# A change to a kernel

A Trainium2 kernel in raw Bass. Each change is traced through the code before it is run; then its result is given, and at the end why.

## The inputs

The reference program's inputs, by name, type and shape:

~~~text
x: float32 [3125, 256]
src: int32 [53125]
dst: int32 [53125]
edge_weight1: float32 [53125, 1]
node_vec1: float32 [3125, 1]
L0_gnn_att_w1: float32 [513, 256]
L0_gnn_att_b1: float32 [256]
L0_gnn_att_w2: float32 [256, 1]
L0_gnn_att_b2: float32 [1]
L0_gnn_mlp_w1: float32 [256, 256]
L0_gnn_mlp_b1: float32 [256]
L0_gnn_mlp_w2: float32 [256, 256]
L0_gnn_mlp_b2: float32 [256]
~~~

## The kernel

This version passes the check below. Parts that the changes do not touch are left out, as marked.

~~~python
import concourse.bass as bass
from concourse import mybir
from contextlib import ExitStack
def hyperbolic_gnn_layer(nc, x, src, dst, dist, att_w1, att_b1, att_w2, att_b2,
                         mlp_w1, mlp_b1, mlp_w2, mlp_b2, out):
    fp32 = mybir.dt.float32
    bf16 = mybir.dt.bfloat16
    i32 = mybir.dt.int32
    ALU = mybir.AluOpType
    ACT = mybir.ActivationFunctionType
    AX = mybir.AxisListType
    N, D = x.shape
    E = src.shape[0]
    P = 128
    NP = 125
    NB = N // NP
    EC = E // NP
    PAIR = 2 * P
    TG = 16
    PG = TG // 2
    LAG = 12
    NPAIR = (E + NB * (PAIR - 1)) // PAIR
    NG = -(-NPAIR // PG)
    assert NB * NP == N and EC * NP == E and NG % 2 == 1
    NPAIR = NG * PG
    J = 2 * NPAIR
    EPS = 1e-7
    SELF_MAX = -1.0000001
    MAGIC = 12582912.0
    NQ = -(-NB // 4)
    CHAIN = 11
    CHAIN_A = 6
    SC = 19
    MOVED = 160
    HOT = 4
    assert MOVED % HOT == 0
    SCATTERS = (EC - MOVED) // SC
    SC_LEFT = EC - MOVED - SCATTERS * SC
    LOW = 64
    WORD = 4096
    assert N < WORD
    ROOT50 = 50.0 ** 0.5
    sorted_dram = nc.dram_tensor("sorted_edges", (P * J, 2), fp32).ap()
    node_dram = nc.dram_tensor("node_rows", (N, 2 * D), fp32).ap()
    ctx = ExitStack()
    with ctx:
        def sb(name, shape, dt=fp32):
            return ctx.enter_context(nc.sbuf_tensor(name, shape, dt))
        def pb(name, shape, dt=fp32):
            return ctx.enter_context(nc.psum_tensor(name, shape, dt))
        def sem(name):
            return ctx.enter_context(nc.semaphore(name))
        parts = [sb(f"node_part{k}", [P, NB, 2 * D], bf16) for k in range(3)]
        sums = sb("sums", [P, NB, D])
        gathered = sb("gathered", [P, PG, 2, 2 * D])
        tangents = sb("tangents", [P, 2, TG, D])
        recs = sb("recs", [P, J + 6, 4])
        dist_parts = sb("dist_parts", [P, J + 6, 3], bf16)
        onehot = sb("onehot", [P, 2 * TG, P], bf16)
        onehot_t = sb("onehot_t", [P, 2, 2, P], bf16)
        weighted = sb("weighted", [P, 2, 2, P])
# ... lines 62 to 70 left out
        before = sb("before", [P, P])
# ... lines 72 to 78 left out
        neg0 = sb("neg0", [P, 2, 2])
        mink = sb("mink", [P, TG])
        xy = sb("xy", [P, 2, TG])
        uu = sb("uu", [P, 2, TG])
        logit = sb("logit", [P, 2, TG])
        wt = [sb(f"wt{k}", [P, TG]) for k in range(13)]
        weight = sb("weight", [P, 2, TG])
        small = sb("small", [P, 24, NB])
        counts = sb("counts", [P, NB])
# ... lines 88 to 91 left out
        def col(k):
            return sort[0:NP, k * EC:(k + 1) * EC]
# ... lines 94 to 111 left out
        tile_hot = flat_recs[:, J:J + HOT * J // 2].bitcast(bf16).rearrange("p (a j) -> p a j", a=HOT)
        slot_hot = onehot[:, 0:HOT, :]
        slot_val = onehot[:, HOT:7 * HOT, :].rearrange("p (a k) m -> p a k m", a=HOT)
        raw = sort[:, 0:2 * J].rearrange("p (j c) -> p j c", c=2)
        word = sort[:, 2 * J:3 * J]
# ... lines 117 to 123 left out
        hT = hidden[:, :, :, :].rearrange("p a i d -> p a (i d)")
        spare = onehot[:, :, :].rearrange("p t n -> p (t n)").bitcast(fp32)
        pf, rest = (spare[:, 2 * k * D:2 * (k + 1) * D].rearrange("p (a d) -> p a d", a=2) for k in range(2))
        w1c = spare[:, 4 * D:5 * D]
        b1row = spare[:, 5 * D:6 * D]
        w1c_parts = onehot[:, :, :].rearrange("p t n -> p (t n)")[:, 12 * D:15 * D].rearrange("p (k d) -> p k d", k=3)
        rest_d = hidden[:, :, :, :].rearrange("p a k d -> p (a k d)")[:, 0:J + 6]
        pair_iota = sb("pair_iota", [1, NPAIR])
        pair_acc = sb("pair_acc", [1, NPAIR])
        slot_idx = sb("slot_idx", [P, 2, SC], i32)
        slot_rec = sb("slot_rec", [P, 2, SC, 2])
        def quad_buffers(k):
            flat = parts[1][:, :, :].rearrange("p b d -> p (b d)").bitcast(fp32)
            return [flat[:, i * 1024:(i + 1) * 1024].rearrange("p (c n) -> p c n", c=2)
                    for i in range(2 * k, 2 * k + 2)]
        sumT, hidT = quad_buffers(0), quad_buffers(1)
        self_tangents = parts[0][0:NP, :, :].rearrange("p b d -> p (b d)").bitcast(fp32) \
            .rearrange("p (b d) -> p b d", d=D)
        mw1, mw2 = (parts[2][:, 4 * k:4 * k + 2, :].rearrange("p b d -> p (b d)").bitcast(fp32)
                    .rearrange("p (c d) -> p c d", c=2)[:, :, 0:D] for k in range(2))
        def quad(q):
            return range(4 * q, min(NB, 4 * q + 4))
        CHUNKS = (range(0, 10), range(10, 18), range(18, NB))
        def order(chunk):
            return [b for even in chunk[::2] for b in (even + 1, even) if b < chunk.stop]
        h_ps, z_ps, turn_ps, agg_ps = ([pb(f"{name}_ps{k}", [P, 2 * D]) for k in range(2)]
                                       for name in ("h", "z", "turn", "agg"))
        at_ps = [t[:, 0:P].bitcast(bf16) for t in turn_ps]
        def two(bank):
            return bank[:, :].rearrange("p (k d) -> p k d", k=2)
        s = {}
        for name in (
                "edges_in", "weights_in", "x_in", "mlp_in",
                "consts_ready", "pool_step", "pool_turn", "defaults", "w1_zeroed", "w1c_split", "table_zeros", "table_tails",
                "fill_out", "vec", "counted", "count_ps", "sort_done", "slot_filled",
                "scattered0", "scattered1", "recs_in", "tile_iota",
                "terms_ready", "hots_built", "hots_scaled", "hots_used", "recs_ready", "sort_over", "sums_zero", "base_done",
                "x_summed", "x_squared", "x_centred", "var_ready", "std_ready", "rstd_ready", "h_ready", "sq_setup", "theta_ready", "root_ready",
                "log_arg", "log_ready", "coef_ready", "ht_ps", "ht_sb", "pq_ps", "pf_ready",
                "part0", "rest_ready", "part1", "part2", "q_ready", "h_out", "q_out",
                "buckets_ready", "idx_ready", *(f"gath{j}" for j in range(PG)), "onehots", "at_ready",
                "at_copied", "expanded", "silu_done", "neg_done", "mink_done", "xy_done",
                "u_ready", "sq_done", "dot_done", "w_vec", "w_act", "weighted_ready",
                "agg_summed", "agg_added", "h_back", "x_back", "tail_agg", "self_u", "self_sq",
                "tail_ask", "tail_say", "t_ps", "t_sb", "m1_ps", "m1_sb", "m2_ps",
                "o_ready", "o_dot", "h_used", "o_sq", "y_begin", "y_scaled", "y_even", "y_ready", "y_sq", "out_ready", "out_done"):
            s[name] = sem(name)
        def wait(eng, name, value):
            if not (isinstance(value, int) and value <= 0):
                eng.wait_ge(s[name], value)
        block = ctx.enter_context(nc.Block())
        def groups(eng, body):
            for g in range(3):
                body((0, g))
            with eng.Fori(1, (NG - 1) // 2) as i:
                body((i, 1))
                body((i, 2))
        def at(g, per, plus):
            i, o = g
            return per * o + plus if isinstance(i, int) else i * (2 * per) + (per * o + plus)
        def pair(g, j, n):
            return (g[0], g[1] + (j + n) // PG), (j + n) % PG
        def there(g):
            return not (isinstance(g[0], int) and g[1] < 0)
        def pairs_left(per_pair, lag):
            for n in range(lag):
                per_pair(*pair((0, NG - 1), PG - lag, n))
        @block.sync
        def _(sp):
            for a, d in ((src, src_i), (dst, dst_i), (dist, dist_in)):
                sp.dma_start(d, a.rearrange("(p t) -> p t", p=NP)).then_inc(s["edges_in"], 16)
            sp.dma_start(xin, x.rearrange("(b l) d -> l b d", l=NP)).then_inc(s["x_in"], 16)
            for half in range(2):
                sp.dma_start(w1[:, :, half * D:(half + 1) * D],
                             att_w1[half * D:(half + 1) * D, :].rearrange("(c p) d -> p c d", p=P)) \
                    .then_inc(s["weights_in"], 16)
            for a, d in ((att_w1[2 * D:2 * D + 1, :], w1c), (att_b1[None, :], b1row),
                         (att_w2.rearrange("d o -> o d"), w2row), (mlp_b2[None, :], mb2row)):
                sp.dma_start(d[:, :], a.broadcast_to((P, D))).then_inc(s["weights_in"], 16)
            for c in range(2):
                sp.dma_start(mb1col[:, c:c + 1], mlp_b1[c * P:(c + 1) * P][:, None]).then_inc(s["weights_in"], 16)
            sp.dma_start(b2col[:, :], att_b2[None, :].broadcast_to((P, 1))).then_inc(s["weights_in"], 16)
            sp.wait_ge(s["defaults"], 1)
            sp.dma_start(sorted_dram.rearrange("(p j) c -> p (j c)", p=P),
                         flat_recs[:, 0:2 * J]).then_inc(s["fill_out"], 16)
            for k in range(3):
                sp.dma_start(parts[k][NP:P, :, 0:D],
                             flat_recs[NP:P, None, J * 3:J * 3 + D // 2].bitcast(bf16).broadcast_to((P - NP, NB, D))) \
                    .then_inc(s["table_zeros"], 16)
            sp.wait_ge(s["w1c_split"], 1)
            for k in range(3):
                sp.dma_start(parts[k][NP:P, :, D:2 * D],
                             w1c_parts[NP:P, k, None, :].broadcast_to((P - NP, NB, D))).then_inc(s["table_tails"], 16)
            rows = node_dram.rearrange("(b l) d -> l b d", l=NP)
            sp.wait_ge(s["h_ready"], NB)
            sp.dma_start(rows[:, :, 0:D], h).then_inc(s["h_out"], 16)
            sp.wait_ge(s["q_ready"], NB)
            sp.dma_start(rows[:, :, D:2 * D], xin).then_inc(s["q_out"], 16)
            for slot in range(2):
                sp.wait_ge(s[f"scattered{slot}"],
                           16 * (SC * ((SCATTERS + 1 - slot) // 2) + (SC_LEFT if SCATTERS % 2 == slot else 0)))
            sp.wait_ge(s["hots_built"], 4 * MOVED)
            sp.wait_ge(s["hots_scaled"], 4 * MOVED)
            sp.dma_start(raw.rearrange("p j c -> p (j c)"),
                         sorted_dram.rearrange("(p j) c -> p (j c)", p=P)).then_inc(s["recs_in"], 16)
            sp.wait_ge(s["expanded"], NPAIR)
            sp.wait_ge(s["u_ready"], J)
            sp.dma_start(h, rows[:, :, 0:D]).then_inc(s["h_back"], 16)
            for a, d in ((mlp_w1, mw1), (mlp_w2, mw2)):
                sp.dma_start(d, a.rearrange("(c p) d -> p c d", p=P)).then_inc(s["mlp_in"], 16)
            sp.wait_ge(s["agg_summed"], NPAIR)
            sp.wait_ge(s["sq_done"], J)
            sp.dma_start(xin, x.rearrange("(b l) d -> l b d", l=NP)).then_inc(s["x_back"], 16)
            for n, chunk in enumerate(CHUNKS):
                sp.wait_ge(s["out_ready"], n + 1)
                sp.dma_start(out[chunk.start * NP:chunk.stop * NP, :].rearrange("(b l) d -> l b d", l=NP),
                             xin[:, chunk.start:chunk.stop, :]).then_inc(s["out_done"], 16)
            sp.wait_ge(s["out_done"], 16 * len(CHUNKS))
        @block.gpsimd
        def _(pool):
            n = [0]
            def step(ins):
                n[0] += 1
                ins.then_inc(s["pool_step"], 1)
                pool.wait_ge(s["pool_step"], n[0])
            g = nc.gpsimd
            step(g.memset(recs[:, :, :], 0.0))
            pool.nop().then_inc(s["defaults"], 1)
            step(g.memset(ones[:, :], 1.0))
            step(g.affine_select(out=ident[:, :], in_=ones[:, :], compare_op=ALU.is_equal, fill=0.0, base=0,
# ... lines 254 to 260 left out
                        allow_small_or_imprecise_dtypes=True))
            step(g.tensor_copy(iota_b[:, :], iota_f[:, :]))
            pool.nop().then_inc(s["consts_ready"], 1)
            pool.wait_ge(s["weights_in"], 16 * 9)
            g.memset(w1[0:1, 0, :], 0.0).then_inc(s["w1_zeroed"], 1)
            pool.wait_ge(s["sort_done"], 1)
            pool.wait_ge(s["fill_out"], 16)
            pool.wait_ge(s["table_zeros"], 48)
            g.iota(tile_iota, pattern=[[1, J]], base=0, channel_multiplier=0,
                   allow_small_or_imprecise_dtypes=True).then_inc(s["tile_iota"], 1)
            def scatter(i, slot, first_use, count, cols=SC):
                base = i * (2 * SC) + slot * SC
                if not first_use:
                    pool.wait_ge(s[f"scattered{slot}"], count * (16 * SC))
                g.tensor_copy(slot_idx[0:NP, slot, 0:cols], row_i[:, bass.ds(base, cols)]).then_inc(s["slot_filled"], 1)
                g.tensor_copy(slot_rec[0:NP, slot, 0:cols, :], rec_src[:, bass.ds(base, cols), :]).then_inc(s["slot_filled"], 1)
                pool.wait_ge(s["slot_filled"], i * 4 + 2 * slot + 2)
                pool.nop().then_inc(s["pool_turn"], 1)
                for c in range(cols):
                    g.indirect_dma_start(sorted_dram,
                                         bass.IndirectOffsetOnAxis(ap=slot_idx[0:NP, slot, c:c + 1], axis=0),
                                         slot_rec[0:NP, slot, c, :], None).then_inc(s[f"scattered{slot}"], 16)
            steps = SCATTERS
            scatter(0, 0, True, 0)
            scatter(0, 1, True, 0)
            with pool.Fori(1, steps // 2) as i:
                scatter(i, 0, False, i)
                scatter(i, 1, False, i)
            if steps % 2:
                scatter(steps // 2, 0, False, steps // 2)
            if SC_LEFT:
                scatter(steps // 2, steps % 2, False, steps // 2, SC_LEFT)
            pool.wait_ge(s["recs_ready"], 1)
            pool.wait_ge(s["h_out"], 16)
            pool.wait_ge(s["q_out"], 16)
            pool.wait_ge(s["part2"], NB)
            pool.wait_ge(s["sq_setup"], NB)
            pool.wait_ge(s["h_used"], 1)
            dst_of = recs[:, :, 1].bitcast(i32)
            def gather(gr):
                for j in range(PG):
                    wait(pool, "expanded", at(gr, PG, j + 1 - PG))
                    wait(pool, "u_ready", at(gr, TG, 2 * j + 2 - TG))
                    g.tensor_copy(idx_now[:, j, :], dst_of[:, bass.ds(at(gr, TG, 2 * j), 2)]) \
                        .then_inc(s["idx_ready"], 1)
                    pool.wait_ge(s["idx_ready"], at(gr, PG, j + 1))
                    pool.nop().then_inc(s["pool_turn"], 1)
                    for k in range(2):
                        g.indirect_dma_start(gathered[:, j, k, :], None, node_dram,
                                             bass.IndirectOffsetOnAxis(ap=idx_now[:, j, k:k + 1], axis=0)) \
                            .then_inc(s[f"gath{j}"], 16)
            groups(pool, gather)
        @block.tensor
        def _(pe):
            t = nc.tensor
            pe.wait_ge(s["consts_ready"], 1)
            pe.wait_ge(s["counted"], 1)
            t.matmul(agg_ps[0][0:NP, 0:NB], before[0:NP, 0:NP], counts[0:NP, :], start=True, stop=True)
            t.matmul(agg_ps[1][:, 0:NB], ones[0:NP, :], counts[0:NP, :], start=True, stop=True).then_inc(s["count_ps"], 1)
            pe.wait_ge(s["weights_in"], 16 * 9)
            pe.wait_ge(s["h_ready"], NB)
            pe.wait_ge(s["w1_zeroed"], 1)
            def turn(b):
                wait(pe, "ht_sb", b - 1)
                for c in range(2):
                    last = t.transpose(turn_ps[b % 2][:, c * NP:(c + 1) * NP], h[:, b, c * P:(c + 1) * P],
                                       ident[0:NP, 0:NP])
                last.then_inc(s["ht_ps"], 1)
            def move_column(c, slot, first=False, last=False):
                pe.wait_ge(s["hots_built"], c * 4 + 4)
                pe.wait_ge(s["hots_scaled"], c * 4 + 4)
                for k in range(6):
                    ins = t.matmul(agg_ps[k // 3][:, 0:J], slot_val[0:NP, slot, k, :], tile_hot[0:NP, slot, :],
                                   start=(first and k % 3 == 0), stop=(last and k % 3 == 2))
                ins.then_inc(s["hots_used"], 1)
            turn(0)
            for b in range(NB):
                if b + 1 < NB:
                    turn(b + 1)
                pe.wait_ge(s["ht_sb"], b + 1)
                wait(pe, "pf_ready", b - 1)
                wait(pe, "q_ready", b - 1)
                for bank, half in ((z_ps, 0), (h_ps, 1)):
                    for c in range(2):
                        last = t.matmul(bank[b % 2][0:NP, 0:D], hT[:, b % 2, c * NP:(c + 1) * NP],
                                        w1[:, c, half * D:(half + 1) * D], start=(c == 0), stop=(c == 1))
                last.then_inc(s["pq_ps"], 1)
            for slot in range(HOT):
                move_column(slot, slot, first=(slot == 0))
            with pe.Fori(1, MOVED // HOT - 1) as i:
                for slot in range(HOT):
                    move_column(i * HOT + slot, slot)
            for slot in range(HOT):
                move_column(MOVED - HOT + slot, slot, last=(slot == HOT - 1))
            bucket = [t.alloc_register(f"pe_bucket{j}") for j in range(2)]
            pe.wait_ge(s["buckets_ready"], 1)
            pe.wait_ge(s["part2"], NB)
            pe.wait_ge(s["table_zeros"], 48)
            pe.wait_ge(s["table_tails"], 48)
            pe.wait_ge(s["sq_setup"], NB)
            def turn_onehots(gr, j):
                slot, ring = j % 2, (gr[1] % 2) * TG + 2 * j
                wait(pe, "onehots", at(gr, 3 * PG, 3 * j + 3))
                wait(pe, "at_copied", at(gr, PG, j - 1))
                for k in range(2):
                    last = t.transpose(at_ps[slot][:, k * P:(k + 1) * P], onehot[:, ring + k, :], ident_b[:, :])
                last.then_inc(s["at_ready"], 1)
            def load_bucket(gr, j):
                t.reg_load(bucket[j % 2], bucket_of[0:1, bass.ds(at(gr, PG, j), 1)])
            def expand(gr, j):
                slot = j % 2
                b = t.snap(bucket[slot])
                wait(pe, "at_copied", at(gr, PG, j + 1))
                wait(pe, f"gath{j}", at(gr, 32, 32))
                wait(pe, "u_ready", at(gr, TG, 2 * j - 2))
                wait(pe, "silu_done", at(gr, PG, j - 1))
                for k in range(2):
                    h_out, z_out = (bank[slot][:, k * D:(k + 1) * D] for bank in (h_ps, z_ps))
                    for part in range(3):
                        for o, half in ((h_out, 0), (z_out, 1)):
                            t.matmul(o, onehot_t[:, slot, k, :],
                                     parts[part][:, bass.ds(b, 1), half * D:(half + 1) * D],
                                     start=(part == 0), stop=(part == 2 and half == 0))
                    last = t.matmul(z_out, ident[:, :], gathered[:, j, k, D:2 * D], start=False, stop=True)
                last.then_inc(s["expanded"], 1)
            def add_up(gr, j):
                if not there(gr):
                    return
                slot, par = j % 2, gr[1] % 2
                wait(pe, "weighted_ready", at(gr, TG, 2 * j + 2))
                wait(pe, "agg_added", at(gr, PG, j + 1))
                for k in range(2):
                    last = t.matmul(agg_ps[slot][0:NP, 0:D], weighted[:, slot, k, 0:NP],
                                    tangents[:, par, 2 * j + k, :], start=(k == 0), stop=(k == 1))
                last.then_inc(s["agg_summed"], 1)
            def pe_group(gr):
                for j in range(PG):
                    expand(gr, j)
                    turn_onehots(*pair(gr, j, 2))
                    load_bucket(*pair(gr, j, 1))
                    add_up(*pair(gr, j, -LAG - 1))
            turn_onehots((0, 0), 0)
            turn_onehots((0, 0), 1)
# ... lines 404 to 407 left out
            def turn_sums(q):
                pe.wait_ge(s["tail_agg"], q + 1)
                wait(pe, "t_sb", 2 * q)
                for c in range(2):
                    for n, b in enumerate(quad(q)):
                        last = t.transpose(turn_ps[c][:, n * NP:(n + 1) * NP], sums[0:NP, b, c * P:(c + 1) * P],
                                           ident[0:NP, 0:NP])
                last.then_inc(s["t_ps"], 1)
# ... lines 416 to 435 left out
        def _(act):
# ... lines 437 to 452 left out
            for b in range(NB):
                wait(act, "x_squared", NB if b == 0 else 0)
                a.activation(xin[:, b, :], xin[:, b, :], ACT.Identity, bias=small[0:NP, 14, b:b + 1]) \
                    .then_inc(s["x_centred"], 1)
# ... lines 457 to 474 left out
            def scale_column(c, slot, first_use=False):
                if not first_use:
                    act.wait_ge(s["hots_used"], c + (1 - HOT))
                act.wait_ge(s["hots_built"], c * 4 + 1)
                for k in range(2, 6):
                    part = (*word_parts, *dist_terms)[k]
                    a.activation(slot_val[0:NP, slot, k, :], slot_hot[0:NP, slot, :], ACT.Copy,
                                 scale=part[:, bass.ds(c + (EC - MOVED), 1)]).then_inc(s["hots_scaled"], 1)
            def copy_turn(b):
                act.wait_ge(s["ht_ps"], b + 1)
                wait(act, "pq_ps", b - 1)
                a.activation(hT[:, b % 2, 0:2 * NP], turn_ps[b % 2][:, 0:2 * NP], ACT.Copy).then_inc(s["ht_sb"], 1)
            def second_part(b):
                act.wait_ge(s["rest_ready"], 2 * b + 2)
                a.activation(parts[1][0:NP, b, :].rearrange("p (a d) -> p a d", a=2), rest[0:NP, :, :], ACT.Copy) \
                    .then_inc(s["part1"], 1)
            def self_square(b):
                act.wait_ge(s["self_u"], b + 1)
                wait(act, "self_sq", b - 1)
                a.activation(square_out[0:NP, b % 2, 0:D - 1], self_u[:, b % 2, 1:D], ACT.Square,
                             accum_out=small[0:NP, 17, b:b + 1]).then_inc(s["self_sq"], 1)
# ... lines 496 to 519 left out
            def say(o, i, f, scale=1.0, cols=range(NB)):
                n_said[0] += 1
                act.wait_ge(s["tail_ask"], n_said[0])
                a.activation(small[0:NP, o, cols.start:cols.stop], small[0:NP, i, cols.start:cols.stop], f,
                             scale=scale).then_inc(s["tail_say"], 1)
# ... lines 525 to 527 left out
            def copy_turned(gr, j):
                slot = j % 2
                wait(act, "at_ready", at(gr, PG, j + 1))
                wait(act, "expanded", at(gr, PG, j - 1))
                a.activation(onehot_t[:, slot, :, :].rearrange("p k e -> p (k e)"), at_ps[slot], ACT.Copy) \
                    .then_inc(s["at_copied"], 1)
            def hidden_layer(gr, j):
                slot = j % 2
                wait(act, "expanded", at(gr, PG, j + 1))
                wait(act, "dot_done", at(gr, TG, 2 * j - 2))
                a.activation(hidden[:, slot, :, :], two(z_ps[slot]), ACT.Silu) \
                    .then_inc(s["silu_done"], 1)
            def square_tangents(gr, j):
                if not there(gr):
                    return
                par = gr[1] % 2
                for k in range(2):
                    wait(act, "u_ready", at(gr, TG, 2 * j + k + 1))
                    wait(act, "sq_done", at(gr, TG, 2 * j + k - 1))
                    a.activation(square_out[:, k, 0:D - 1], tangents[:, par, 2 * j + k, 1:D], ACT.Square,
                                 accum_out=uu[:, par, 2 * j + k:2 * j + k + 1]).then_inc(s["sq_done"], 1)
            def roots(gr):
# ... lines 550 to 558 left out
                a.preload_act_table_set("natural_log_exp_and_others")
                wait(act, "dot_done", at(gr, TG, TG))
                for n, (after, o, i, f, scale, bias) in enumerate(asks):
                    wait(act, "w_vec", at(gr, CHAIN, after))
                    if n in (1, 3):
                        wait(act, "w_act", at(gr, CHAIN_A, n))
                    a.activation(o[:, :], i if n == 4 else i[:, :], f, scale=scale, bias=bias).then_inc(s["w_act"], 1)
            def weigh_onehots(gr, j):
                if not there(gr):
                    return
                slot, par = j % 2, gr[1] % 2
                wait(act, "w_vec", at(gr, CHAIN, CHAIN))
                wait(act, "agg_summed", at(gr, PG, j - 1))
                for k in range(2):
                    a.activation(weighted[:, slot, k, 0:NP], onehot[:, par * TG + 2 * j + k, 0:NP], ACT.Copy,
                                 scale=weight[:, par, 2 * j + k:2 * j + k + 1]).then_inc(s["weighted_ready"], 1)
            def act_group(gr):
                for j in range(PG):
                    weigh_onehots(*pair(gr, j, -LAG))
                    hidden_layer(gr, j)
                    copy_turned(*pair(gr, j, 2))
                    square_tangents(*pair(gr, j, -1))
                    if j == 1:
                        roots((gr[0], gr[1] - 1))
# ... lines 583 to 587 left out
            groups(act, act_group)
            square_tangents((0, NG - 1), PG - 1)
            roots((0, NG - 1))
            pairs_left(weigh_onehots, LAG)
            def square_outs(q):
                for b in quad(q):
                    act.wait_ge(s["o_ready"], b + 1)
                    wait(act, "o_sq", b - 1)
                    a.activation(square_out[0:NP, b % 2, 0:D - 1], sums[0:NP, b, 1:D], ACT.Square,
                                 accum_out=small[0:NP, 18, b:b + 1]).then_inc(s["o_sq"], 1)
# ... lines 598 to 617 left out
            def square_ys(chunk):
                for b in order(chunk):
                    if b % 2:
                        a.activation(sums[0:NP, b, :], sums[0:NP, b, :], ACT.Copy, scale=small[0:NP, 8, b:b + 1]) \
                            .then_inc(s["y_scaled"], 1)
                for b in order(chunk):
                    n_y[0] += 1
                    act.wait_ge(s["y_ready"], n_y[0])
                    wait(act, "y_sq", n_y[0] - 2)
                    a.activation(square_out[0:NP, n_y[0] % 2, 0:D - 1], sums[0:NP, b, 1:D], ACT.Square,
                                 accum_out=small[0:NP, 13, b:b + 1]).then_inc(s["y_sq"], 1)
# ... lines 629 to 636 left out
        def _(dve):
            v = nc.vector
            n = [0]
            def step(ins):
                n[0] += 1
                ins.then_inc(s["vec"], 1)
                dve.wait_ge(s["vec"], n[0])
            def mark(ins):
                n[0] += 1
                ins.then_inc(s["vec"], 1)
                return n[0]
            def sm(k, rows=NP):
                return small[0:rows, k, :]
# ... lines 650 to 658 left out
            dve.wait_ge(s["vec"], n[0])
            dve.nop().then_inc(s["counted"], 1)
            step(v.memset(ones_row, 1.0))
            step(v.tensor_copy(dst_f, dst_i))
# ... lines 663 to 675 left out
            step(v.tensor_scalar(off[0:NP, 4, :], off[0:NP, 3, :], -1.0, None, ALU.add))
            dve.nop().then_inc(s["base_done"], 1)
            def rank(b):
                return mark(v.tensor_tensor_scan(scans[b % 3], ones_row, inds[b], off[0:NP, 4, b:b + 1],
                                                 ALU.mult, ALU.add))
            ranked, picked = rank(0), 0
            for b in range(NB + 1):
                ranks, ranked = ranked, rank(b + 1) if b + 1 < NB else 0
                if b:
                    dve.wait_ge(s["vec"], picked)
                if b > 1:
                    mark(v.tensor_tensor(pos, pos, picks[(b - 1) % 2], ALU.add))
                if b < NB:
                    dve.wait_ge(s["vec"], ranks)
                    picked = mark(v.tensor_tensor(pos if b == 0 else picks[b % 2], inds[b], scans[b % 3], ALU.mult))
                if b == NB - 8:
                    dve.wait_ge(s["x_squared"], NB)
# ... lines 693 to 703 left out
            step(v.tensor_copy(row_i, pos))
            dve.nop().then_inc(s["sort_done"], 1)
            dve.wait_ge(s["weights_in"], 16 * 9)
            step(v.tensor_scalar(nb2col[:, :], b2col[:, :], -1.0, None, ALU.mult))
# ... lines 708 to 710 left out
            step(v.tensor_tensor(w1c_parts[:, 2, :], w1c[:, :], w1c_parts[:, 1, :], ALU.subtract))
            dve.nop().then_inc(s["w1c_split"], 1)
            dve.wait_ge(s["h_ready"], NB)
            step(v.tensor_scalar(sm(3), h[:, :, 0], 1.0 + EPS, None, ALU.max))
            step(v.tensor_scalar(sm(4), sm(3), -1.0, None, ALU.add))
            step(v.scalar_tensor_tensor(sm(5), sm(3), 1.0, sm(4), ALU.add, ALU.mult))
            dve.nop().then_inc(s["theta_ready"], 1)
            dve.wait_ge(s["root_ready"], 2)
            step(v.tensor_tensor(sm(8), sm(6), sm(3), ALU.add))
            dve.nop().then_inc(s["log_arg"], 1)
            step(v.tensor_scalar(sm(7), sm(7), 1e-15, None, ALU.max))
            step(v.reciprocal(sm(10), sm(7)))
            dve.wait_ge(s["log_ready"], 1)
            step(v.tensor_tensor(sm(11), sm(9), sm(10), ALU.mult))
            dve.nop().then_inc(s["coef_ready"], 1)
            step(v.tensor_tensor(sm(12), h[:, :, 0], h[:, :, 0], ALU.mult))
            step(v.tensor_tensor(sm(12), sm(2), sm(12), ALU.subtract))
# ... lines 728 to 740 left out
            def build_column(c, slot, first_use=False):
                here = bass.ds(c + (EC - MOVED), 1)
                if not first_use:
                    dve.wait_ge(s["hots_used"], c + (1 - HOT))
                v.tensor_scalar(slot_hot[0:NP, slot, :], iota_b[0:NP, :], slot_f[:, here], None,
                                ALU.is_equal).then_inc(s["hots_built"], 1)
                v.tensor_scalar(tile_hot[0:NP, slot, :], tile_iota[0:NP, :], tile_f[:, here], None,
                                ALU.is_equal).then_inc(s["hots_built"], 1)
                for k in range(2):
                    v.tensor_scalar(slot_val[0:NP, slot, k, :], iota_b[0:NP, :], slot_f[:, here],
                                    word_parts[k][:, here], ALU.is_equal, ALU.mult).then_inc(s["hots_built"], 1)
            def third_part(b):
                dve.wait_ge(s["part1"], b + 1)
                v.tensor_tensor(parts[2][0:NP, b, :].rearrange("p (a d) -> p a d", a=2), rest[0:NP, :, :],
                                parts[1][0:NP, b, :].rearrange("p (a d) -> p a d", a=2),
                                ALU.subtract).then_inc(s["part2"], 1)
# ... lines 757 to 787 left out
            step(v.memset(bucket_of[:, NPAIR:NPAIR + 1], 0))
            dve.nop().then_inc(s["buckets_ready"], 1)
            asked = [0]
            def ask():
                asked[0] += 1
                dve.nop().then_inc(s["tail_ask"], 1)
                dve.wait_ge(s["tail_say"], asked[0])
            step(v.tensor_scalar(sm(14), h[:, :, 0], EPS, None, ALU.max))
            step(v.reciprocal(sm(0), sm(14)))
            dve.wait_ge(s["self_sq"], NB)
            step(v.tensor_tensor(sm(1), h[:, :, 0], sm(12), ALU.mult))
            step(v.tensor_tensor(sm(1), sm(1), h[:, :, 0], ALU.add))
            step(v.tensor_tensor(sm(1), sm(1), sm(1), ALU.mult))
            step(v.tensor_tensor(sm(2), sm(17), sm(1), ALU.subtract))
            step(v.tensor_scalar(sm(2), sm(2), EPS, None, ALU.max))
            step(v.reciprocal(sm(3), sm(2)))
            step(v.tensor_scalar(sm(4), sm(12), -1.0, -1.0, ALU.mult, ALU.add))
            step(v.scalar_tensor_tensor(sm(19), sm(12), 1.0, sm(4), ALU.subtract, ALU.mult))
            ask()
            step(v.tensor_tensor(sm(21), sm(20), sm(12), ALU.subtract))
            ask()
            step(v.tensor_tensor(sm(5), sm(22), sm(22), ALU.mult))
            step(v.scalar_tensor_tensor(sm(19), sm(5), 50.0, sm(3), ALU.min, ALU.mult))
            ask()
            dve.nop().then_inc(s["h_used"], 1)
            dve.wait_ge(s["recs_in"], 16)
            dve.wait_ge(s["hots_used"], MOVED)
            step(v.tensor_tensor(word, raw[:, :, 0], agg_ps[0][:, 0:J], ALU.add))
            step(v.tensor_copy(word_i, word))
            step(v.tensor_scalar(recs[:, 0:J, 1].bitcast(i32), word_i, WORD - 1, None, ALU.bitwise_and))
            step(v.tensor_scalar(high_i, word_i, WORD.bit_length() - 1, None, ALU.logical_shift_right))
            step(v.tensor_copy(recs[:, 0:J, 0], high_i))
            step(v.memset(recs[:, J:, :], 0.0))
            dve.nop().then_inc(s["recs_ready"], 1)
            step(v.tensor_scalar(recs[:, :, 0], recs[:, :, 0], -1.0, None, ALU.add))
            step(v.tensor_tensor(recs[:, 0:J, 2], raw[:, :, 1], agg_ps[1][:, 0:J], ALU.add))
            dve.nop().then_inc(s["sort_over"], 1)
            step(v.tensor_copy(dist_parts[:, :, 0], recs[:, :, 2]))
            step(v.tensor_tensor(rest_d, recs[:, :, 2], dist_parts[:, :, 0], ALU.subtract))
            step(v.tensor_copy(dist_parts[:, :, 1], rest_d))
            step(v.tensor_tensor(dist_parts[:, :, 2], rest_d, dist_parts[:, :, 1], ALU.subtract))
            dve.nop().then_inc(s["agg_added"], 1)
            dve.nop().then_inc(s["agg_added"], 1)
            bucket = [v.alloc_register(f"dve_bucket{j}") for j in range(2)]
            def build_onehot(gr, j, k):
                ring = (gr[1] % 2) * TG + 2 * j
                wait(dve, "weighted_ready", at(gr, TG, 2 * j + 2 - 2 * TG))
                v.tensor_scalar(onehot[:, ring + k, 0:NP], iota_b[:, 0:NP],
                                recs[:, bass.ds(at(gr, TG, 2 * j + k), 1), 0], None,
                                ALU.is_equal).then_inc(s["onehots"], 1)
            def build_distance(gr, j):
                ring = (gr[1] % 2) * TG + 2 * j
                v.tensor_copy(onehot[:, ring:ring + 2, NP:P], dist_parts[:, bass.ds(at(gr, TG, 2 * j), 2), :]) \
                    .then_inc(s["onehots"], 1)
            def attention_dot(gr, j, k):
                if not there(gr):
                    return
                slot, par = j % 2, gr[1] % 2
                wait(dve, "silu_done", at(gr, PG, j + 1))
                wait(dve, "dot_done", at(gr, TG, 2 * j + k - 1))
                v.tensor_tensor_reduce(out=dot_out[:, k, :], in0=hidden[:, slot, k, :], in1=w2row[:, :],
                                       scale=1.0, scalar=0.0, op0=ALU.mult, op1=ALU.add,
                                       accum_out=logit[:, par, 2 * j + k:2 * j + k + 1]) \
                    .then_inc(s["dot_done"], 1)
            def load_bucket(gr, j):
                if there(gr):
                    v.reg_load(bucket[j % 2], bucket_of[0:1, bass.ds(at(gr, PG, j), 1)])
            def add_sums(gr, j):
                if not there(gr):
                    return
                b = v.snap(bucket[j % 2])
                wait(dve, "agg_summed", at(gr, PG, j + 1))
                wait(dve, "agg_added", at(gr, PG, j + 2))
                v.tensor_tensor(sums[0:NP, bass.ds(b, 1), :], agg_ps[j % 2][0:NP, None, 0:D],
                                sums[0:NP, bass.ds(b, 1), :], ALU.add).then_inc(s["agg_added"], 1)
            def vec_pair(gr, j, between):
                slot, par = j % 2, gr[1] % 2
                new, old = pair(gr, j, 3), pair(gr, j, -1)
                build_onehot(*new, 0)
                wait(dve, "expanded", at(gr, PG, j + 1))
                v.scalar_tensor_tensor(neg0[:, slot, :], two(h_ps[slot])[:, :, 0], -1.0,
                                       gathered[:, j, :, 0], ALU.mult, ALU.mult).then_inc(s["neg_done"], 1)
                build_onehot(*new, 1)
                build_distance(*new)
                between(0)
                wait(dve, "neg_done", at(gr, PG, j + 1))
                for k in range(2):
                    wait(dve, "mink_done", at(gr, TG, 2 * j + k - 1))
                    v.tensor_tensor_reduce(out=mink_out[:, k, 0:D - 1], in0=h_ps[slot][:, k * D + 1:(k + 1) * D],
                                           in1=gathered[:, j, k, 1:D], scale=1.0,
                                           scalar=neg0[:, slot, k:k + 1], op0=ALU.mult, op1=ALU.add,
                                           accum_out=mink[:, 2 * j + k:2 * j + k + 1]).then_inc(s["mink_done"], 1)
                between(1)
                add_sums(*pair(gr, j, -LAG - 2))
                attention_dot(*old, 0)
                wait(dve, "mink_done", at(gr, TG, 2 * j + 2))
                v.tensor_scalar(xy[:, par, 2 * j:2 * j + 2], mink[:, 2 * j:2 * j + 2], SELF_MAX, None,
                                ALU.min).then_inc(s["xy_done"], 1)
                between(2)
                attention_dot(*old, 1)
                wait(dve, "xy_done", at(gr, PG, j + 1))
                for k in range(2):
                    v.scalar_tensor_tensor(tangents[:, par, 2 * j + k, :], h_ps[slot][:, k * D:(k + 1) * D],
                                           xy[:, par, 2 * j + k:2 * j + k + 1], gathered[:, j, k, 0:D],
                                           ALU.mult, ALU.add).then_inc(s["u_ready"], 1)
                between(3)
            PLACES = ((0, 0), (0, 1), (0, 2), (1, 0), (1, 1), (2, 0), (2, 1), (2, 2), (2, 3), (3, 0), (3, 1))
            assert len(PLACES) == CHAIN
            def to_weight(gr, step_no):
                if not there(gr):
                    return
                par = gr[1] % 2
                xys = xy[:, par, :]
                wait(dve, "w_vec", at(gr, CHAIN, step_no - 1))
                if step_no == 1:
                    ins = v.tensor_scalar(wt[0][:, :], xys, -1.0, -1.0, ALU.mult, ALU.add)
                elif step_no == 2:
                    ins = v.tensor_tensor(wt[7][:, :], tangents[:, par, :, 0], tangents[:, par, :, 0], ALU.mult)
                elif step_no == 3:
                    ins = v.scalar_tensor_tensor(wt[1][:, :], xys, 1.0, wt[0][:, :], ALU.subtract, ALU.mult)
                elif step_no == 4:
                    wait(dve, "sq_done", at(gr, TG, TG))
                    ins = v.tensor_tensor(wt[8][:, :], uu[:, par, :], wt[7][:, :], ALU.subtract)
                elif step_no == 5:
                    ins = v.tensor_scalar(wt[8][:, :], wt[8][:, :], EPS, None, ALU.max)
                elif step_no == 6:
                    wait(dve, "w_act", at(gr, CHAIN_A, 2))
                    ins = v.tensor_tensor(wt[5][:, :], wt[3][:, :], xys, ALU.subtract)
                elif step_no == 7:
                    wait(dve, "w_act", at(gr, CHAIN_A, 5))
                    ins = v.tensor_scalar(wt[11][:, :], wt[9][:, :], 1.0, None, ALU.add)
                elif step_no == 8:
                    ins = v.reciprocal(wt[12][:, :], wt[11][:, :])
                elif step_no == 9:
                    ins = v.tensor_tensor(wt[0][:, :], wt[12][:, :], recs[:, bass.ds(at(gr, TG, 0), TG), 2],
                                          ALU.mult)
                elif step_no == 10:
                    wait(dve, "w_act", at(gr, CHAIN_A, 6))
                    ins = v.scalar_tensor_tensor(wt[1][:, :], wt[10][:, :], ROOT50, wt[6][:, :],
                                                 ALU.min, ALU.mult)
                else:
                    ins = v.tensor_tensor(weight[:, par, :], wt[0][:, :], wt[1][:, :], ALU.mult)
                ins.then_inc(s["w_vec"], 1)
            def vec_group(gr):
                for j in range(PG):
                    def between(place):
                        if (j, place) in PLACES:
                            to_weight((gr[0], gr[1] - 1), PLACES.index((j, place)) + 1)
                    vec_pair(gr, j, between)
                    load_bucket(*pair(gr, j, -LAG - 1))
            for j in range(3):
                for k in range(2):
                    build_onehot((0, 0), j, k)
                build_distance((0, 0), j)
            dve.wait_ge(s["sums_zero"], 1)
            groups(dve, vec_group)
            add_sums(*pair((0, NG - 1), PG - 1, -LAG - 1))
            for k in range(2):
                attention_dot((0, NG - 1), PG - 1, k)
            for step_no in range(1, CHAIN + 1):
                to_weight((0, NG - 1), step_no)
            def last_sums(gr, j):
                load_bucket(gr, j)
                add_sums(gr, j)
            pairs_left(last_sums, LAG + 1)
            dve.wait_ge(s["h_back"], 16)
            dve.wait_ge(s["agg_added"], NPAIR + 2)
            def trail(ins):
                mark(ins)
                dve.wait_ge(s["vec"], n[0] - 1)
            def fix_component_0(q):
                b0, b1 = quad(q).start, quad(q).stop
                for b in quad(q):
                    trail(v.tensor_tensor_reduce(out=mink_out[0:NP, b % 2, 0:D - 1], in0=h[:, b, 1:D],
                                                 in1=sums[0:NP, b, 1:D], scale=1.0, scalar=0.0, op0=ALU.mult,
                                                 op1=ALU.add, accum_out=small[0:NP, 23, b:b + 1]))
                dve.wait_ge(s["vec"], n[0])
                step(v.tensor_tensor(sums[0:NP, b0:b1, 0], small[0:NP, 23, b0:b1], small[0:NP, 0, b0:b1], ALU.mult))
                dve.nop().then_inc(s["tail_agg"], 1)
            def self_logmap(q):
                for b in quad(q):
                    mark(v.scalar_tensor_tensor(self_tangents[:, b, :], h[:, b, :], small[0:NP, 12, b:b + 1],
                                                h[:, b, :], ALU.mult, ALU.add))
                dve.wait_ge(s["vec"], n[0])
                for b in quad(q):
                    mark(v.scalar_tensor_tensor(self_tangents[:, b, :], self_tangents[:, b, :],
                                                small[0:NP, 20, b:b + 1], mb2row[0:NP, :], ALU.mult, ALU.add))
                dve.wait_ge(s["vec"], n[0])
            def out_dot(b):
                dve.wait_ge(s["o_ready"], b + 1)
                wait(dve, "o_dot", b - 1)
                v.tensor_tensor_reduce(out=dot_out[0:NP, b % 2, 0:D - 1], in0=h[:, b, 1:D], in1=sums[0:NP, b, 1:D],
                                       scale=1.0, scalar=0.0, op0=ALU.mult, op1=ALU.add,
                                       accum_out=small[0:NP, 16, b:b + 1]).then_inc(s["o_dot"], 1)
# ... lines 982 to 1018 left out
            for e, o in ((7, 21), (8, 22)):
                step(v.tensor_tensor(sm(e), sm(e), sm(11), ALU.mult))
                step(v.tensor_tensor(sm(o), sm(o), sm(10), ALU.mult))
                step(v.tensor_tensor(sm(e), sm(e), sm(o), ALU.add))
            dve.nop().then_inc(s["y_begin"], 1)
            dve.wait_ge(s["x_back"], 16)
            odd = [0]
            def make_ys(chunk):
                for b in order(chunk):
                    if b % 2:
# ... lines 1029 to 1031 left out
                        dve.wait_ge(s["y_scaled"], odd[0])
                    else:
                        if b + 1 == chunk.stop:
                            v.tensor_scalar(sums[0:NP, b, :], sums[0:NP, b, :], small[0:NP, 8, b:b + 1], None,
# ... lines 1036 to 1039 left out
            def finish(chunk):
                b0, b1 = chunk.start, chunk.stop
                dve.wait_ge(s["y_sq"], b1)
                step(v.tensor_scalar(small[0:NP, 14, b0:b1], small[0:NP, 13, b0:b1], 1.0, None, ALU.add))
                ask()
                step(v.tensor_copy(sums[0:NP, b0:b1, 0], small[0:NP, 15, b0:b1]))
                step(v.tensor_tensor(xin[:, b0:b1, :], xin[:, b0:b1, :], sums[0:NP, b0:b1, :], ALU.add))
                dve.nop().then_inc(s["out_ready"], 1)
            for n_chunk, chunk in enumerate(CHUNKS):
                make_ys(chunk)
# ... lines 1050 to 1052 left out
_INS = ["x", "src", "dst", "edge_weight1", "L0_gnn_att_w1", "L0_gnn_att_b1", "L0_gnn_att_w2", "L0_gnn_att_b2",
        "L0_gnn_mlp_w1", "L0_gnn_mlp_b1", "L0_gnn_mlp_w2", "L0_gnn_mlp_b2"]
def kernel(**inputs):
# ... lines 1056 to 1061 left out
    for name in _INS:
# ... lines 1063 to 1066 left out
        args.append(nc.dram_tensor(f"in_{name}_dram", a.shape, _mybir.dt.from_np(a.dtype), kind="ExternalInput").ap())
    shape = inputs["x"].shape
    args.append(nc.dram_tensor("out_0_dram", shape, _mybir.dt.from_np(_np.dtype("float32")),
# ... lines 1070 to 1074 left out
~~~

## The check

Each version is built for the chip and then run in the instruction-level simulator with its race detector on. The run must end, and the outputs must be finite and agree with the reference within bounds. A version can fail by a data race, a semaphore race, a deadlock, NaN or inf, wrong values, a read of memory that it has not written, or a refusal by the build. The simulator fills memory that was never written with NaN and refuses most reads of bytes that still belong to an earlier tile.

## Change 1, to the kernel above

~~~diff
--- before.py
+++ after.py
@@ -161,7 +161,7 @@
                 "x_summed", "x_squared", "x_centred", "var_ready", "std_ready", "rstd_ready", "h_ready", "sq_setup", "theta_ready", "root_ready",
                 "log_arg", "log_ready", "coef_ready", "ht_ps", "ht_sb", "pq_ps", "pf_ready",
                 "part0", "rest_ready", "part1", "part2", "q_ready", "h_out", "q_out",
-                "buckets_ready", "idx_ready", *(f"gath{j}" for j in range(PG)), "onehots", "at_ready",
+                "buckets_ready", "idx_ready", *(f"gath{j}" for j in range(PG)), "onehots", "distances", "dist_split", "at_ready",
                 "at_copied", "expanded", "silu_done", "neg_done", "mink_done", "xy_done",
                 "u_ready", "sq_done", "dot_done", "w_vec", "w_act", "weighted_ready",
                 "agg_summed", "agg_added", "h_back", "x_back", "tail_agg", "self_u", "self_sq",
@@ -297,6 +297,12 @@
             pool.wait_ge(s["sq_setup"], NB)
             pool.wait_ge(s["h_used"], 1)
             dst_of = recs[:, :, 1].bitcast(i32)
+            FIRST = 4
+            def place_distance(gr, j):
+                ring = (gr[1] % 2) * TG + 2 * j
+                wait(pool, "weighted_ready", at(gr, TG, 2 * j + 2 - 2 * TG))
+                g.tensor_copy(onehot[:, ring:ring + 2, NP:P], dist_parts[:, bass.ds(at(gr, TG, 2 * j), 2), :]) \
+                    .then_inc(s["distances"], 1)
             def gather(gr):
                 for j in range(PG):
                     wait(pool, "expanded", at(gr, PG, j + 1 - PG))
@@ -309,7 +315,16 @@
                         g.indirect_dma_start(gathered[:, j, k, :], None, node_dram,
                                              bass.IndirectOffsetOnAxis(ap=idx_now[:, j, k:k + 1], axis=0)) \
                             .then_inc(s[f"gath{j}"], 16)
+                    if isinstance(gr[0], int) and gr[1] == 0:
+                        if j == 1:
+                            pool.wait_ge(s["dist_split"], 1)
+                            for first in range(FIRST):
+                                place_distance(gr, first)
+                    else:
+                        place_distance(*pair(gr, j, -FIRST))
             groups(pool, gather)
+            for j in range(PG - FIRST, PG):
+                place_distance((0, NG - 1), j)
         @block.tensor
         def _(pe):
             t = nc.tensor
@@ -360,7 +375,8 @@
             pe.wait_ge(s["sq_setup"], NB)
             def turn_onehots(gr, j):
                 slot, ring = j % 2, (gr[1] % 2) * TG + 2 * j
-                wait(pe, "onehots", at(gr, 3 * PG, 3 * j + 3))
+                wait(pe, "onehots", at(gr, TG, 2 * j + 2))
+                wait(pe, "distances", at(gr, PG, j + 1))
                 wait(pe, "at_copied", at(gr, PG, j - 1))
                 for k in range(2):
                     last = t.transpose(at_ps[slot][:, k * P:(k + 1) * P], onehot[:, ring + k, :], ident_b[:, :])
@@ -826,6 +842,7 @@
             step(v.tensor_tensor(rest_d, recs[:, :, 2], dist_parts[:, :, 0], ALU.subtract))
             step(v.tensor_copy(dist_parts[:, :, 1], rest_d))
             step(v.tensor_tensor(dist_parts[:, :, 2], rest_d, dist_parts[:, :, 1], ALU.subtract))
+            dve.nop().then_inc(s["dist_split"], 1)
             dve.nop().then_inc(s["agg_added"], 1)
             dve.nop().then_inc(s["agg_added"], 1)
             bucket = [v.alloc_register(f"dve_bucket{j}") for j in range(2)]
@@ -835,10 +852,6 @@
                 v.tensor_scalar(onehot[:, ring + k, 0:NP], iota_b[:, 0:NP],
                                 recs[:, bass.ds(at(gr, TG, 2 * j + k), 1), 0], None,
                                 ALU.is_equal).then_inc(s["onehots"], 1)
-            def build_distance(gr, j):
-                ring = (gr[1] % 2) * TG + 2 * j
-                v.tensor_copy(onehot[:, ring:ring + 2, NP:P], dist_parts[:, bass.ds(at(gr, TG, 2 * j), 2), :]) \
-                    .then_inc(s["onehots"], 1)
             def attention_dot(gr, j, k):
                 if not there(gr):
                     return
@@ -868,7 +881,6 @@
                 v.scalar_tensor_tensor(neg0[:, slot, :], two(h_ps[slot])[:, :, 0], -1.0,
                                        gathered[:, j, :, 0], ALU.mult, ALU.mult).then_inc(s["neg_done"], 1)
                 build_onehot(*new, 1)
-                build_distance(*new)
                 between(0)
                 wait(dve, "neg_done", at(gr, PG, j + 1))
                 for k in range(2):
@@ -938,7 +950,6 @@
             for j in range(3):
                 for k in range(2):
                     build_onehot((0, 0), j, k)
-                build_distance((0, 0), j)
             dve.wait_ge(s["sums_zero"], 1)
             groups(dve, vec_group)
             add_sums(*pair((0, NG - 1), PG - 1, -LAG - 1))
~~~

### Trace

1. The diff, hunk by hunk.
   - Semaphore list: `distances` and `dist_split` are added.
   - Pool, before `gather`: `FIRST = 4` and `place_distance`, a GpSimd copy from `dist_parts` to `onehot[:, ring:ring + 2, NP:P]`, which increments `distances`.
   - Pool, in `gather` and after `groups`: calls of `place_distance` (four at group 0, j = 1; one per pair later; four at the tail).
   - PE `turn_onehots`: `onehots` is now counted two per pair, with a new wait on `distances`.
   - DVE: a nop increments `dist_split`. `build_distance` and its calls in the prologue and `vec_pair` are removed.

2. Operand legality. `onehot` and `dist_parts` are SBUF bf16 tensors, and both sides of the copy have shape [P, 2, 3]. The Trainium skill bars GpSimd from PSUM, and neither operand is there. This closes.

3. Does `dist_parts` reach Pool complete? Its last writer is `step(v.tensor_tensor(dist_parts[:, :, 2], ...))`. `step` waits for completion on `vec`, and only then does `dve.nop().then_inc(s["dist_split"], 1)` run. Pool waits `dist_split` >= 1 at group 0, j = 1, before its first copy. All J + 6 columns are written. This closes.

4. Can waiting for `dist_split` inside the gathers close a cycle at the start? Pool has passed `h_used` and `recs_ready`. DVE reaches `dist_split` after `recs_in` and `hots_used`, plus its own steps. `recs_in` depends on the scatters, which Pool issued earlier. DVE needs no gather before that nop, so the start moves.

5. Is the early content of `onehot` still in use when pairs 0 to 3 are placed? They touch rows 0 to 7, columns 125 to 127. `slot_hot` and `slot_val` live there. PE's reads of `slot_val` and, through PE's `hots_scaled` wait, ACT's reads of `slot_hot` end by `hots_used` = MOVED, which DVE waits for before `dist_split`. `w1c_parts` begins at element 12 * 256 = 3072, row 24, read by the `table_tails` DMA. Row 24 is pair 12, placed by Pool after `expanded` >= 9, and PE passed `wait_ge(s["table_tails"], 48)` before its first expand. Ordered.

6. Ring reuse in a middle trip. Number pairs absolutely. At the gather for pair n + 8 Pool waits `expanded` >= n + 1 and `u_ready` >= 2n + 2, then places pair m = n + 4. The old columns 125 to 127 of that slot belong to pair m - 16 and are read by PE's transpose of that pair. That transpose precedes `expand` of pair n in PE's program, and the skill states that PE matmuls start and complete in program order, so `expanded` >= n + 1 covers it. ACT's `weigh_onehots` reads only 0:NP, as DVE writes only 0:NP, so Pool shares no bytes with them. No race.

7. Counting of `onehots`. `build_onehot` gives two increments per pair. For (g, j) the wait is 16g + 2j + 2, which is twice the pair number plus one. For pair 0 that is 2, and for pair 9 it is 20. The new factor matches the removed third increment.

8. Middle-trip progress. PE turns pair m after `expand` of m - 2 = n + 2. Pool's placement needs only pair n expanded and its tangents, plus `weighted_ready` >= 2(m - 16) + 2. That is `weigh_onehots` of pair n - 12, issued by ACT at its pair n. For m = 4: Pool needs `expanded` >= 1 and `u_ready` >= 2, while PE needs `distances` >= 5 after expanding pair 2. Pool gets there. No cycle in the steady state.

9. The total of `distances`. Group 0 gives pairs 0 to 3, that is 4. Each of groups 1 to NG - 1 gives 8: `pair(gr, j, -FIRST)` covers the last four pairs of the previous group and the first four of its own. `range(PG - FIRST, PG)` at (0, NG - 1) gives 4. Sum: 4 + 8(NG - 1) + 4 = 8 NG = NPAIR. `groups` runs exactly NG groups, as 3 + 2((NG - 1)/2 - 1) = NG.

10. Does any consumer ask for more than NPAIR? `pe_group` issues `turn_onehots(*pair(gr, j, 2))` for every j without a guard. In the last group, j = 6 gives `pair(gr, 6, 2)` = group NG, pair 0. Its wait is `at(gr, PG, 1)` = 8 NG + 1 = NPAIR + 1. At j = 7 it is NPAIR + 2.

11. Could the omitted PE lines 404 to 407 keep `pe_group` from running on the last group? The call is not printed, but ACT's side is: `groups(act, act_group)` runs `copy_turned(*pair(gr, j, 2))` unguarded for all NG groups. It waits `at_ready` >= 8 NG + 1 at j = 6 of the last group. `turn_onehots` increments `at_ready` once per pair, always after waiting `distances` >= pair + 1. So `at_ready` = NPAIR + 1 requires `distances` = NPAIR + 1, whatever those lines contain, short of a different producer of `at_ready`.

12. What supplied it before? `vec_pair` built `new = pair(gr, j, 3)` including the distance columns, running three pairs past the end. With the prologue's three pairs that made NPAIR + 3 pairs, or 3 NPAIR + 9 increments. The `J + 6` columns of `recs` and `dist_parts` exist for this overrun. The removed `build_distance(*new)` therefore served the two extra turns, while the Pool version stops at the true end. `onehots` still reaches 2 NPAIR + 6, so only `distances` is short.

13. Consequence in the last group. PE finishes `expand` of pair NPAIR - 2, then blocks in `turn_onehots` for NPAIR + 1. Pair NPAIR - 1 is never expanded. ACT blocks on `at_ready`, and DVE blocks on `expanded` >= NPAIR in its last `vec_pair`. Pool's tail copies need `weighted_ready` only for pairs up to NPAIR - 17, so they complete and Pool ends with nothing more to increment. Sync sits at `wait_ge(s["expanded"], NPAIR)`. No engine can move.

14. Weighing. Steps 3 to 8 leave memory ordering and the steady state clean. The shortfall of `distances` (NPAIR supplied, NPAIR + 2 demanded) is met on every schedule in the last group, before any output is stored. The forecast is a run that never ends.

Verdict before the run: it deadlocks (chance of passing: 3 in 100).

### Result

The version deadlocked.

~~~text
DeadlockException: Deadlock detected!
simulate(): machine quiescent with 6 timeline(s) still parked — deadlock:
  The program has branches, so an instruction said to be still to come may never run.
  Core 0: PE is stuck at I-4549 (EventSemaphore, just before kernel.py:382): distances (Sem165) is 232 and must be >= 233. Everything found on this core that adds to it has run; PL I-1379 (TensorCopy, kernel.py:304) is the last in program order.
  Core 0: PL is stuck at I-10351 (EventSemaphore, just after kernel.py:304): barrier_Pool_Activation_PE_DVE_SP_gather (Sem96) is 0 and must be >= 4. PE I-10344 (Drain, just after kernel.py:448) would add 1, but comes 243 instructions after I-4549, where PE is stuck; 3 more instructions would add to it.
  Core 0: SP is stuck at I-84 (EventSemaphore, just before kernel.py:231): expanded (Sem169) is 231 and must be >= 232. PE I-3426 (Matmult, kernel.py:400) adds 1 on each pass of its loop, and PE is stuck in that loop at I-4549; 15 more instructions would add to it.
  Core 0: DVE is stuck at I-9527 (TensorScalarPtr, kernel.py:881): expanded (Sem169) is 231 and must be >= 232. PE I-3426 (Matmult, kernel.py:400) adds 1 on each pass of its loop, and PE is stuck in that loop at I-4549; 15 more instructions would add to it.
  Core 0: ACT is stuck at I-6449 (EventSemaphore, just before kernel.py:548): at_ready (Sem167) is 232 and must be >= 233. PE I-3435 (Matmult, kernel.py:382) adds 1 on each pass of its loop, and PE is stuck in that loop at I-4549; 15 more instructions would add to it.
~~~

## Trying a fix

Steps 9 to 12 found it: PE's `distances` is 232, the NPAIR placements, and must reach 233 for the extra `turn_onehots`, while ACT's `at_ready` is 232 of 233. A repair must supply two pairs past the end; Pool's tail is the place, since the last copy already stands there.

~~~diff
--- before.py
+++ after.py
@@ -324,6 +324,6 @@
                         place_distance(*pair(gr, j, -FIRST))
             groups(pool, gather)
-            for j in range(PG - FIRST, PG):
-                place_distance((0, NG - 1), j)
+            for j in range(PG - FIRST, PG + 2):
+                place_distance(*pair((0, NG - 1), j, 0))
         @block.tensor
         def _(pe):
~~~

The tail now gives six placements, so `distances` reaches NPAIR + 2 = 234, the largest count asked. The new copies read columns J to J + 3 of the J + 6 and write rows 16 to 19, whose old transposes lie before the last gather's `expanded` wait. Their largest `weighted_ready` wait is for pair NPAIR - 15, which ACT weighs at its pair NPAIR - 3. The remaining risk is a fault in the left-out tail. Chance of passing: 93 in 100.

The patched version passed the check.

The run confirms that six tail placements supply both extra turns and that no second fault that the check finds lay behind the deadlock; the patched version was not run on a chip. The patch cures the fault: PE's two look-ahead turns get their distance columns again, copied from the zero padding that `dist_parts` holds from column J on. It takes back no part of the change.

## Why change 1 failed

The rule is that a producer must also supply the unguarded look-ahead turns of its consumer. It comes from the code's counts, which the message bears out. Before the change `build_distance(*new)` with `pair(gr, j, 3)`, plus three prologue pairs, covered 235 pairs. A chip would be harmed too (not run): the Trainium skill's page on debugging hangs names unsatisfiable semaphore waits as a cause.

The trace in hindsight. The forecast was right. Steps 9 and 10 decided it, and step 13 named the parking places of PE, ACT, DVE and SP as the message prints them, and Pool's copies as finished.

Step 11 touched the left-out PE lines and avoided guessing by going through ACT's printed `copy_turned`; the message confirms PE stuck in that turn. The patched version keeps the gather-loop placements and the `dist_split` wait, so its pass supports steps 3 to 8 in the simulator only.

To carry over. When a producer moves to another engine in a software-pipelined loop, compare its total increments with the largest value that any consumer waits for, including unguarded look-ahead iterations past the last item.
